# A change to a kernel

A Trainium2 kernel in raw Bass for eight cores. Each change is traced through the code before it is run; then its result is given, and at the end why.

## The inputs

From the reference program:

~~~python
kernel_name = 'mk_seq_preln_d1_jaxref_1024_7ed302'
def setup_inputs(seed: int = 0):
    np.random.seed(seed)
    _w = jnp.asarray
    def _L0_attn_setup():
        import jax, jax.numpy as jnp
        import numpy as np
        H = 16
        LN_EPS = 1e-05
        def _layernorm(x, g, b):
            mu = jnp.mean(x, axis=-1, keepdims=True)
            var = jnp.mean(jnp.square(x - mu), axis=-1, keepdims=True)
            return (x - mu) * jax.lax.rsqrt(var + LN_EPS) * g + b
        key = jax.random.key(seed)
        ks = jax.random.split(key, 4)
        B, T, D = (32, 1024, 1024)
        s = 1.0 / np.sqrt(D)
        return {'x': jax.random.normal(ks[0], (B, T, D), dtype=jnp.float32), 'ln_g': jnp.ones((D,), jnp.float32), 'ln_b': jnp.zeros((D,), jnp.float32), 'Wq': jax.random.normal(ks[1], (D, D), dtype=jnp.float32) * s, 'bq': jnp.zeros((D,), jnp.float32), 'Wk': jax.random.normal(ks[2], (D, D), dtype=jnp.float32) * s, 'bk': jnp.zeros((D,), jnp.float32), 'Wv': jax.random.normal(ks[3], (D, D), dtype=jnp.float32) * s, 'bv': jnp.zeros((D,), jnp.float32)}
    _L0_attn_in = _L0_attn_setup()
    def _L0_ffn_setup():
        import jax, jax.numpy as jnp
        import numpy as np
        DIM = 1024
        HIDDEN = 3072
        SCALE = 1.0 / 127.0
        def _dequant(w_int, dtype):
            return w_int.astype(dtype) * jnp.asarray(SCALE, dtype)
        key = jax.random.key(seed)
        k_x, k_g, k_u, k_d = jax.random.split(key, 4)
        x = jax.random.normal(k_x, (4, 2048, DIM), dtype=jnp.float32)
        w_gate = jax.random.randint(k_g, (HIDDEN, DIM), -127, 128, dtype=jnp.int32)
        w_up = jax.random.randint(k_u, (HIDDEN, DIM), -127, 128, dtype=jnp.int32)
        w_down = jax.random.randint(k_d, (DIM, HIDDEN), -127, 128, dtype=jnp.int32)
        return {'x': x, 'w_gate': w_gate, 'w_up': w_up, 'w_down': w_down}
    _L0_ffn_in = _L0_ffn_setup()
    _d = {
        "L0_attn_x": _L0_attn_in["x"],
        "L0_attn_ln_g": _L0_attn_in["ln_g"],
        "L0_attn_ln_b": _L0_attn_in["ln_b"],
        "L0_attn_Wq": _L0_attn_in["Wq"],
        "L0_attn_bq": _L0_attn_in["bq"],
        "L0_attn_Wk": _L0_attn_in["Wk"],
        "L0_attn_bk": _L0_attn_in["bk"],
        "L0_attn_Wv": _L0_attn_in["Wv"],
        "L0_attn_bv": _L0_attn_in["bv"],
        "L0_ffn_w_gate": _L0_ffn_in["w_gate"],
        "L0_ffn_w_up": _L0_ffn_in["w_up"],
        "L0_ffn_w_down": _L0_ffn_in["w_down"],
    }
    _x0 = _d["L0_attn_x"]
    _d["L0_attn_x"] = jax.random.normal(jax.random.fold_in(jax.random.key(seed), 1), (16, 2048, 1024), dtype=_x0.dtype)
    del _x0
    return _d
~~~

## The kernel

This version passes the check below. Parts that the changes do not touch are left out, as marked.

~~~python
import numpy as np
import concourse.bass as bass
import concourse.mybir as mybir
from concourse.bass_utils import run_bass_kernel_spmd
F32 = mybir.dt.float32
BF16 = mybir.dt.bfloat16
I32 = mybir.dt.int32
AF = mybir.ActivationFunctionType
AX = mybir.AxisListType
OP = mybir.AluOpType
NCORES = 8
T = 2048
D = 1024
HID = 3072
NSEQ = 2
TOK = NSEQ * T
NCH = TOK // 128
CPS = T // 128
NDT = D // 128
NHC = HID // 128
NBLK = TOK // 512
NPAIR = NHC // 2
NSB = TOK // 1024
EPS = 1e-5
QS = 1.0 / 127.0
KB = 1024
SEQ = (3, 2, 6, 1, 5, 4, 7)
BANK = {3: "P", 2: "Q", 1: "R", 5: "P", 4: "Q", 7: "R", 6: "T"}
ASUM = {1: (11, 22, OP.add), 2: (21, 22, OP.add), 5: (11, 12, OP.add),
        6: (21, 11, OP.subtract), 7: (12, 22, OP.subtract)}
BSUM = {1: (11, 22, OP.add), 3: (12, 22, OP.subtract), 4: (21, 11, OP.subtract),
        6: (11, 12, OP.add), 7: (21, 22, OP.add)}
APLAIN = {3: 11, 4: 22}
BPLAIN = {2: 11, 5: 22}
APLACE = {1: 0, 2: 1, 5: 2, 6: 3, 7: 4, 3: 5, 4: 6}
BPLACE = {1: 0, 3: 1, 4: 2, 6: 3, 7: 4, 2: 5, 5: 6}
WBLOCK = {11: 5, 22: 6, 12: 7, 21: 8}
class Prog:
    ENGINES = ("sync", "gpsimd", "vector", "scalar", "tensor")
    SIGNAL = {"tensor": "te", "vector": "dv", "scalar": "ac", "gpsimd": "po"}
    def __init__(self, nc):
        self.nc = nc
        self.queue = {e: [] for e in self.ENGINES}
        self.count = {}
        self.handle = {}
        for name in self.SIGNAL.values():
            self._sem(name)
    def _sem(self, name):
        if name not in self.handle:
            self.handle[name] = self.nc.semaphore(name).__enter__()
            self.count[name] = 0
        return self.handle[name]
    def _bump(self, name, by):
        h = self._sem(name)
        self.count[name] += by
        return h, (name, self.count[name])
    def op(self, eng, fn, *after, signal=True):
        if not signal:
            self.queue[eng].append((_flat(after), fn, None, 0))
            return None
        h, tok = self._bump(self.SIGNAL[eng], 1)
        self.queue[eng].append((_flat(after), fn, h, 1))
        return tok
    def dma(self, eng, sem, out, in_, *after):
        h, tok = self._bump("d_" + sem, 16)
        self.queue[eng].append((_flat(after), lambda e: e.dma_start(out=out, in_=in_), h, 16))
        return tok
    def bump_dma(self, name):
        return self._bump("d_" + name, 16)
    def put(self, eng, fn, h, after):
        self.queue[eng].append((_flat(after), fn, h, 16))
    def emit(self, block):
        def run(e, eng):
            passed = {}
            own = self.SIGNAL.get(eng)
            for after, fn, h, by in self.queue[eng]:
# ... lines 77 to 82 left out
                if h is not None:
                    inst.then_inc(h, by)
        block.sync(lambda e: run(e, "sync"))
        block.gpsimd(lambda e: run(e, "gpsimd"))
        block.vector(lambda e: run(e, "vector"))
        block.scalar(lambda e: run(e, "scalar"))
        block.tensor(lambda e: run(e, "tensor"))
def _flat(tokens):
    out = []
    for t in tokens:
        if t is None:
            continue
        if not isinstance(t, tuple) or not isinstance(t[0], str):
            out.extend(_flat(t))
        else:
            out.append(t)
    return out
class Slots:
    def __init__(self, n):
        self.n = n
        self.free = [[] for _ in range(n)]
def build():
    nc = bass.Bass("TRN2", target_bir_lowering=False)
    def din(name, shape, dt=F32):
        return nc.dram_tensor(name, shape, dt, kind="ExternalInput").ap()
    def scratch(name, shape, dt):
        return nc.dram_tensor(name, shape, dt, kind="Internal").ap()
# ... lines 110 to 115 left out
    bv_in = din("bv", [D])
    wgu_in = din("wgu", [NPAIR, 2, 128, 4 * 512], I32)
    wd_in = din("wd", [NPAIR, 128, 4 * 512], I32)
    ident_in = din("ident", [128, 128])
    out_hbm = nc.dram_tensor("out", [TOK, D], F32, kind="ExternalOutput").ap()
    s_wgu = scratch("s_wgu", [NPAIR, 2, 128, 7 * 512], BF16)
    s_wd = scratch("s_wd", [7, 128, NPAIR, 512], BF16)
    s_xT = scratch("s_xT", [NCH, 128, 2 * D], BF16)
    s_n = scratch("s_n", [NSB, 7, 4, 128, D], BF16)
    s_g = scratch("s_g", [NCH // 2, 4, 128, NPAIR, 128], F32)
    s_k = scratch("s_k", [TOK, D], F32)
    s_qT = scratch("s_qT", [NDT, 128, TOK], F32)
    s_h = scratch("s_h", [TOK, D], F32)
    s_m = scratch("s_m", [NSEQ, D], F32)
    arena = nc.alloc_sbuf_tensor("arena", [128, 207 * KB], mybir.dt.uint8)
    base = nc.lookup_mloc(arena).addr
    def A(name, shape, dt, kb):
        return nc.alloc_sbuf_tensor_at(name, shape, dt, offset=base + int(kb * KB)).ap()
    ident = A("ident_f", [128, 128], F32, 0)
    ones = A("ones", [128, 128], F32, 0.5)
# ... lines 136 to 141 left out
    bq_in_col = A("bq_in_col", [128, NDT], F32, 3.6875)
    mcol = A("mcol", [128, NSEQ, NDT], F32, 3.75)
    rk = A("rk", [128, NSEQ, NDT], F32, 3.875)
    bst = A("bst", [128, 2, 12], F32, 4)
    rq = A("rq", [128, 2, 16], F32, 4.25)
    mrow = A("mrow", [NDT, NSEQ, 128], F32, 4.5)
    att = A("att", [128, NSEQ, NDT, 130], F32, 8)
    x0 = A("x0", [128, 2, D], F32, 16.5)
    t0 = A("t0", [128, D], F32, 24.5)
    hl0 = A("hl0", [128, 2, D], BF16, 28.5)
    kst = A("kst", [128, 2, D], F32, 32.5)
    kmax = A("kmax", [128, NSEQ, D], F32, 40.5)
    ek = A("ek", [128, 2, D], F32, 32.5)
    vs = A("vs", [128, 2, D], F32, 40.5)
    esum = A("esum", [128, D], F32, 48.5)
    qc = A("qc", [128, 2, NDT, 128], F32, 24.5)
    rb = A("rb", [128, D], F32, 32.5)
    yt = A("yt", [128, D], F32, 36.5)
    yhl = A("yhl", [128, 2, D], BF16, 36.5)
    yT = [A(f"yT{i}", [128, 2, NDT, 128], BF16, kb) for i, kb in enumerate((20.5, 28.5))]
    ty = A("ty", [128, D], F32, 40.5)
    nb = A("nb", [128, 4, 512], F32, 44.5)
    nsum = A("nsum", [128, 2, 512], F32, 116.5)
    npr_kept = A("npr", [128, 2, 2, 512], BF16, 120.5)
    npr_q = A("npr_q", [128, 2, 2, 512], BF16, 124.5)
    npr_f = A("npr_f", [128, 2, 2, 512], BF16, 192.5)
    wb = [A(f"wb{i}", [128, 9, 512], BF16, kb) for i, kb in enumerate((160.5, 169.5, 16.5))]
    wsl = [A(f"w{i}", [128, 2, NDT, D], BF16, 52.5 + 32 * i) for i in range(2)]
    stage = A("stage", [128, 2, D], F32, 116.5)
    acc = A("acc", [128, D], F32, 124.5)
    xt = A("xt", [128, 8, 2, NDT, 128], BF16, 128.5)
    x1 = A("x1", [128, 2, D], F32, 160.5)
    wkst = A("wkst", [128, NDT, D], F32, 84.5)
    t1 = A("t1", [128, D], F32, 168.5)
    hl1 = A("hl1", [128, 2, D], BF16, 172.5)
    bk_bc = A("bk_bc", [128, D], F32, 176.5)
    bv_bc = A("bv_bc", [128, D], F32, 180.5)
    m_bc = A("m_bc", [128, NSEQ, D], F32, 184.5)
    kl = A("kl", [128, 3, D], F32, 192.5)
    qs = A("qs", [128, 3, 512], F32, 192.5)
    nx = [A(f"nx{i}", [128, 4, 2, 4, 128], BF16, kb) for i, kb in
          enumerate((160.5, 168.5, 176.5, 184.5, 84.5, 92.5, 100.5, 66.5, 74.5, 128.5))]
    ring = [A(f"ring{i}", [128, 7, 4, 128], BF16, kb) for i, kb in enumerate((108.5, 198.5, 52.5, 59.5))]
    hf = A("hf", [128, 4, 512], F32, 136.5)
    ps = A("ps", [128, 2, 3, 512], F32, 144.5)
    gt = [A(f"gt{i}", [128, 512], F32, kb) for i, kb in enumerate((124.5, 126.5, 156.5, 158.5))]
    hb = A("hb", [128, 4, NPAIR, 128], F32, 16.5)
    hsum = [A(f"hsum{i}", [128, NPAIR, 128], F32, kb) for i, kb in enumerate((192.5, 160.5))]
    hring = [A(f"hr{i}", [128, NPAIR, 2, 128], BF16, kb)
             for i, kb in enumerate((8, 116.5, 128.5, 74.5, 198.5, 108.5, 66.5))]
    wdn = [A(f"wdn{i}", [128, NPAIR, 512], BF16, kb)
           for i, kb in enumerate((40.5, 168.5, 180.5, 84.5, 96.5, 52.5, 136.5))]
    h1 = [A(f"h1{i}", [128, D], F32, kb) for i, kb in enumerate((80.5, 124.5))]
    ost = [A(f"ost{i}", [128, 512], F32, kb) for i, kb in enumerate((134.5, 166.5, 156.5, 158.5))]
    def xbuf(i):
        return x0[:, i, :] if i < 2 else x1[:, i - 2, :]
    pb = [nc.alloc_psum_tensor(f"pb{i}", [128, 512], F32).ap() for i in range(8)]
    pbb = [pb[6 + v].bitcast(BF16) for v in range(2)]
    P = Prog(nc)
    pfree = [[] for _ in range(8)]
    turn = [0]
    def next_bank():
        i = turn[0] % 4
        turn[0] += 1
        return i
    def mm(out, lhsT, rhs, start, stop, *after, signal=False):
        return P.op("tensor", lambda e: e.matmul(out, lhsT, rhs, start=start, stop=stop,
                                                 skip_group_check=True), *after, signal=signal)
    def group(pairs, *after, bank=None, every=0, step=None):
        i = next_bank() if bank is None else bank
        tok = None
        for n, (lhsT, rhs) in enumerate(pairs):
            last = n == len(pairs) - 1
            tok = mm(pb[i], lhsT, rhs, n == 0, last, *((list(after) + pfree[i]) if n == 0 else ()),
                     signal=last)
            if step and (n + 1) % every == 0:
                step()
        return i, tok
    def dve(fn, *after):
        return P.op("vector", fn, *after)
    def act(fn, *after):
        return P.op("scalar", fn, *after)
    def pool(fn, *after):
        return P.op("gpsimd", fn, *after)
    xs = Slots(4)
    xtok = {}
    def load_x(c, i):
        xtok[c] = P.dma("sync", f"x{i}", xbuf(i), x_in[c * 128:(c + 1) * 128, :], xs.free[i])
    load_x(0, 0)
    c_id = P.dma("gpsimd", "c0", ident, ident_in[:, :])
# ... lines 232 to 235 left out
    def moments(src, dst, i, *after):
        a = dve(lambda e: e.bn_stats(out=bst[:, i, 0:6], in_=src[:, 0:512]), *after, bfree[i])
        b = dve(lambda e: e.bn_stats(out=bst[:, i, 6:12], in_=src[:, 512:1024]))
        g = dve(lambda e: e.bn_aggr(out=dst[:, 0:2],
                                    in_=bst[:, i, :].rearrange("p (g x) -> p g x", x=6)), a, b)
        bfree[i] = [g]
        return g
    def stats(c, i):
        s = st[:, c, :]
        g = moments(xbuf(i), s, c % 2, xtok[c])
        dve(lambda e: e.tensor_scalar_add(out=s[:, 2:3], in0=s[:, 1:2], scalar1=EPS), g)
        v = dve(lambda e: e.tensor_scalar(out=s[:, 3:4], in0=s[:, 1:2], scalar1=1.0 + EPS,
                                          scalar2=EPS * EPS, op0=OP.mult, op1=OP.add))
        r = act(lambda e: e.activation(out=s[:, 4:6], in_=s[:, 2:4], func=AF.Sqrt), v)
        q = dve(lambda e: e.reciprocal(out=s[:, 6:8], in_=s[:, 4:6]), r)
        n = dve(lambda e: e.tensor_scalar(out=s[:, 8:10], in0=s[:, 6:8], scalar1=s[:, 0:1],
                                          scalar2=-1.0, op0=OP.mult, op1=OP.mult), q)
        o = dve(lambda e: e.tensor_scalar_add(out=s[:, 10:11], in0=s[:, 6:7], scalar1=1.0))
        return n, o
# ... lines 255 to 258 left out
    def normal(src, scale, shift, j, *after):
        t, hl = tbuf[j], hlbuf[j]
        a = act(lambda e: e.activation(out=t, in_=src, func=AF.Identity, bias=shift, scale=scale),
                *after, tfree[j])
        b = act(lambda e: e.copy(hl[:, 0], t), a, hlfree[j])
        d = dve(lambda e: e.tensor_sub(out=hl[:, 1], in0=t, in1=hl[:, 0]), b, hlfree[j])
        tfree[j] = [d]
        return a, (b, d)
    def turned(j, ready, i, *after):
        hl = hlbuf[j]
        h, tok = P.bump_dma(f"tr{i}")
        P.put("sync", lambda e: e.dma_start_transpose(out=xt[:, i].rearrange("p v a b -> p (v a) b"),
                                                      in_=hl.rearrange("p v d -> p (v d)")),
              h, [ready, *after])
        hlfree[j] = [tok]
        return [tok]
    def turned_first(j, ready, i):
        hl = hlbuf[j]
        out = []
# ... lines 278 to 291 left out
    def weight_pair(w, slot, k, buf, ld):
        hi = act(lambda e: e.activation(out=wsl[slot][:, 0, k, :], in_=buf, func=AF.Copy,
                                        scale=g_col[:, k:k + 1]), ld, c_g, wfree[slot])
        lo = dve(lambda e: e.scalar_tensor_tensor(out=wsl[slot][:, 1, k, :], in0=buf,
                                                  scalar=g_col[:, k:k + 1], in1=wsl[slot][:, 0, k, :],
                                                  op0=OP.mult, op1=OP.subtract), hi)
        wtok[w].append(lo)
    def weight_sum(w, k, buf, ld):
        if k == 0:
            a = dve(lambda e: e.tensor_scalar_mul(out=acc, in0=buf, scalar1=b_col[:, 0:1]),
                    ld, c_b, accfree)
        else:
            a = dve(lambda e: e.scalar_tensor_tensor(out=acc, in0=buf, scalar=b_col[:, k:k + 1],
                                                     in1=acc, op0=OP.mult, op1=OP.add),
                    ld, wsum[w])
        wsum[w] = a
    def weight_tile(w, slot, k):
        i = nst[0] % 2
        nst[0] += 1
        buf = stage[:, i, :]
        ld = P.dma("sync", f"stg{i}", buf, w_in[w][k], stg.free[i])
        weight_sum(w, k, buf, ld)
        weight_pair(w, slot, k, buf, ld)
        stg.free[i] = [wtok[w][-1]]
# ... lines 316 to 330 left out
    def bias_col(w):
        nonlocal accfree
        ld = P.dma("sync", "bqc", bq_in_col, bq_in[:, :])
        i = next_bank()
        for k in range(NDT):
            tok = mm(pb[i][:, k:k + 1], acc[:, k * 128:(k + 1) * 128], ones[:, 0:1], True, True,
                     *((wsum[w], pfree[i]) if k == 0 else ()), signal=k == NDT - 1)
        m = dve(lambda e: e.tensor_add(out=bq_col, in0=bq_in_col, in1=pb[i][:, 0:NDT]), tok, ld)
        pfree[i] = [m]
        accfree = [tok]
        return m
    def project(w, slot, tile, h, *after, bank=None):
        hs = slice(h * 512, (h + 1) * 512)
        pairs = []
        for k in range(NDT):
            for a, b in ((0, 0), (0, 1), (1, 0)):
                pairs.append((tile[:, a, k, :], wsl[slot][:, b, k, hs]))
        return group(pairs, wtok[w][-1], *after, bank=bank)
# ... lines 349 to 353 left out
    NPIECE = 3 * NPAIR
    def piece_load(n):
        i = n % 3
        src = wgu_in[n // 2, n % 2] if n < 2 * NPAIR else wd_in[n - 2 * NPAIR]
        wbl[n] = P.dma("gpsimd", f"wb{i}", wb[i][:, 5:9, :].rearrange("p a b -> p (a b)"), src, wbs.free[i])
    def piece_sum(n):
        buf = wb[n % 3]
        sums, place = (ASUM, APLACE) if n < 2 * NPAIR else (BSUM, BPLACE)
        wbsum[n] = [dve(lambda e, m=m, a=a, b=b, op=op: e.tensor_tensor(
            out=buf[:, place[m], :], in0=buf[:, WBLOCK[a], :], in1=buf[:, WBLOCK[b], :], op=op),
            wbl[n], wbs.free[n % 3]) for m, (a, b, op) in sums.items()]
    def piece_store(n):
        i = n % 3
        if n < 2 * NPAIR:
            t = P.dma("sync", f"wbs{i}", s_wgu[n // 2, n % 2], wb[i][:, 0:7, :].rearrange("p a b -> p (a b)"),
                      wbsum[n])
            wgu_st[n] = t
        else:
            t = P.dma("sync", f"wbs{i}", s_wd[:, :, n - 2 * NPAIR, :].transpose([1, 0, 2]), wb[i][:, 0:7, :],
                      wbsum[n])
            wd_st[n - 2 * NPAIR] = t
        wbs.free[i] = [t]
# ... lines 376 to 381 left out
    def load_k(c):
        i = c % 3
        klk[c] = P.dma("sync", f"kl{i}", kl[:, i, :], s_k[c * 128:(c + 1) * 128, :], kstore[c], kls.free[i])
    def load_xt(n, c):
        i = n % 8
        xready[c] = [P.dma("sync", f"xl{i}", xt[:, i].rearrange("p v a b -> p (v a b)"), s_xT[c],
                           xstore[c], xts.free[i])]
# ... lines 389 to 396 left out
    def prep_a(c):
        sready[c] = stats(c, c % 4)
    def prep_b(c):
        s = st[:, c, :]
        a, nready[c] = normal(xbuf(c % 4), s[:, 7:8], s[:, 9:10], c % 2, sready[c][0])
        xs.free[c % 4] = [a]
    def prep_c(c):
        i = c % 8
        xready[c] = turned(c % 2, nready[c], i, xts.free[i]) if c else turned_first(0, nready[c], i)
        xstore[c] = P.dma("gpsimd", f"xst{i}", s_xT[c],
                          xt[:, i].rearrange("p v a b -> p (v a b)"), xready[c])
# ... lines 408 to 423 left out
    def max_row(s):
        tr = P.op("tensor", lambda e: e.transpose(pb[6][0:NDT, 0:128], mcol[:, s, :], ident),
                  mcols[s], pfree[6])
        m = dve(lambda e: e.tensor_copy(out=mrow[:, s, :], in_=pb[6][0:NDT, 0:128]), tr)
        pfree[6] = [m]
        d = P.dma("sync", f"mst{s}", s_m[s].rearrange("(k p) -> k p", p=128), mrow[:, s, :], m)
        mbc[s] = P.dma("sync", f"mld{s}", m_bc[:, s, :], s_m[s].partition_broadcast(128), d)
# ... lines 431 to 523 left out
    def exps(c):
        nonlocal estok, esfree
        s, i, j = c // CPS, c % 3, c % 2
        a = dve(lambda e: e.tensor_sub(out=kl[:, i, :], in0=kl[:, i, :], in1=m_bc[:, s, :]),
                klk[c], mbc[s])
        b = act(lambda e: e.activation(out=ek[:, j, :], in_=kl[:, i, :], func=AF.Exp), a, ekfree[j])
        kls.free[i] = [b]
        if c % CPS == 0:
            estok = pool(lambda e: e.tensor_copy(out=esum, in_=ek[:, j, :]), b, esfree)
        else:
            estok = pool(lambda e: e.tensor_add(out=esum, in0=esum, in1=ek[:, j, :]), b, estok)
        ekready[c] = (b, estok)
# ... lines 536 to 549 left out
    def sums_done(s):
        nonlocal esfree
        i = next_bank()
        for p in range(NDT):
            tok = mm(pb[i][:, p:p + 1], esum[:, p * 128:(p + 1) * 128], ones[:, 0:1], True, True,
                     *((estok, c_ones, pfree[i]) if p == 0 else ()), signal=p == NDT - 1)
        esfree = [tok]
        r = dve(lambda e: e.reciprocal(out=rk[:, s, :], in_=pb[i][:, 0:NDT]), tok)
        pfree[i] = [r]
        rkready[s] = r
    def attend_done(s, last):
# ... lines 561 to 563 left out
        for n in range(2):
            for q in range(2):
                ps = slice(64 * q, 64 * q + 64)
                m = dve(lambda e, n=n, q=q, ps=ps: e.tensor_tensor(
# ... lines 568 to 570 left out
                    op=OP.mult), r, last, c_att)
                out.append(m)
            pfree[b0 + n] = [out[-2], out[-1]]
        attready[s] = out
# ... lines 575 to 580 left out
    for c in range(NCH):
# ... lines 582 to 587 left out
        for h in range(2):
            hs = slice(h * 512, (h + 1) * 512)
            pi, tok = project("v", 1, xt[:, i], h, xready[c])
            if c == 0 and h == 0:
                max_columns(1)
                vfree = [[mready[0], mready[1]], [mready[0], mready[1]]]
            if c == 0 and h == 1:
                max_row(1)
            m = dve(lambda e, pi=pi, hs=hs, c=c: e.tensor_add(
                out=vs[:, c % 2, hs], in0=pb[pi], in1=bv_bc[:, hs]), tok, c_bv, vfree[c % 2])
            pfree[pi] = [m]
            ev.append(m)
            if h == 0 and c > 0:
                attend(c - 1)
            if h == 0 and (c + 1) % CPS == 0:
                sums_done(c // CPS)
            if h == 0 and c + 1 < NCH:
                exps(c + 1)
        vready[c] = ev
# ... lines 607 to 613 left out
        for n in range(max(c, 2 * c - 28), max(c + 1, 2 * c - 26)):
            if n + 1 < NPIECE:
                piece_load(n + 1)
            piece_sum(n)
            if n > 0:
                piece_store(n - 1)
    piece_store(NPIECE - 1)
    attend(NCH - 1)
    vlast = tok
    klast3 = list(kls.free[0]) + list(kls.free[1]) + list(kls.free[2])
    vend = [vlast, vready[NCH - 1], klast3]
    qstore = {}
    hstore = {}
    qcs = Slots(2)
    qcl = {}
    rbfree = []
    ytfree = []
    tyfree = []
    nbfree = []
    rbtok = {}
    yparts = {}
    yorder = [8 * b + 4 * h + j for b in range(NSB) for j in range(4) for h in range(2)]
    ystart = [attready[1], ekready[NCH - 1][1], vend, wbs.free]
    ysl = {c: n % 2 for n, c in enumerate(yorder)}
    nstore = {}
    nbtok = {}
    nsfree = [[ystart], [ystart]]
    npfree = [[ystart], [ystart], [ystart], [ystart]]
    nmade = {}
    yTfree = [[], []]
    yTtok = [None, None]
    nlow = {}
    nhigh = {}
    def y_fetch(c):
        i = 0
        extra = ystart if c in yorder[:2] else []
        xtok[c] = P.dma("sync", f"x{i}", x0[:, 0, :], x_in[c * 128:(c + 1) * 128, :], xs.free[0], extra)
        qcl[c] = P.dma("sync", f"qc{i}", qc[:, i], s_qT[:, :, c * 128:(c + 1) * 128].transpose([1, 0, 2]),
                       [qstore[(k, c // 4)] for k in range(NDT)], qcs.free[i], extra)
    def y_base(c):
        nonlocal rbfree
        i = 0
        rbtok[c] = act(lambda e: e.activation(out=rb, in_=x0[:, i, :], func=AF.Identity,
                                              bias=st[:, c, 8:9], scale=st[:, c, 10:11]),
                       xtok[c], sready[c], rbfree, ystart if c == yorder[0] else [])
        xs.free[i] = [rbtok[c]]
    def y_part(c, n):
        nonlocal ytfree
        s, i = c // CPS, 0
        b = 6 + n % 2
        heads = range(3 * n, min(3 * n + 3, NDT))
        m_ = len(heads)
        for j, p in enumerate(heads):
            tok = mm(pb[b][:, j * 130:(j + 1) * 130], qc[:, i, p, :], att[:, s, p, :], j == 0, True,
                     *((qcl[c], attready[s], pfree[b]) if j == 0 else ()), signal=j == m_ - 1)
        r = rq[:, n % 2, 0:2 * m_]
        src = pb[b][:, 0:130 * m_].rearrange("p (a b) -> p a b", b=130)
        a = dve(lambda e: e.reciprocal(out=r.rearrange("p (a b) -> p a b", b=2), in_=src[:, :, 128:130]), tok)
        m = dve(lambda e: e.tensor_tensor(
            out=yt[:, 384 * n:384 * n + 128 * m_].rearrange("p (a l) -> p a l", l=64),
            in0=src[:, :, 0:128].rearrange("p a (h l) -> p a h l", l=64),
            in1=r.rearrange("p (a b) -> p a b", b=2).unsqueeze(3).to_broadcast([128, m_, 2, 64]),
            op=OP.mult), a, ytfree)
        pfree[b] = [m]
        yparts.setdefault(c, []).append(m)
        if n == 2:
            qcs.free[i] = [tok]
    ytok = {}
    def y_sum(c):
        nonlocal ytfree
        m = pool(lambda e: e.tensor_add(out=rb, in0=rb, in1=yt), yparts[c], rbtok[c])
        ytfree = [m]
        ytok[c] = m
    def y_var(c):
        s = st3[:, c, :]
        g = moments(rb, s, ysl[c], ytok[c])
        ytok[c] = dve(lambda e: e.tensor_scalar_add(out=s[:, 2:3], in0=s[:, 1:2], scalar1=EPS), g)
    def y_root(c):
        s = st3[:, c, :]
        hstore[c] = P.dma("sync", "hst", s_h[c * 128:(c + 1) * 128, :], rb, ytok[c])
        ytok[c] = act(lambda e: e.activation(out=s[:, 3:4], in_=s[:, 2:3], func=AF.Sqrt), ytok[c])
    def y_scale(c):
        s = st3[:, c, :]
        q = dve(lambda e: e.reciprocal(out=s[:, 4:5], in_=s[:, 3:4]), ytok[c])
        ytok[c] = dve(lambda e: e.tensor_scalar(out=s[:, 5:6], in0=s[:, 4:5], scalar1=s[:, 0:1],
                                                scalar2=-1.0, op0=OP.mult, op1=OP.mult), q)
    def y_norm(c):
        nonlocal rbfree
        s = st3[:, c, :]
        a = act(lambda e: e.activation(out=ty, in_=rb, func=AF.Identity, bias=s[:, 5:6], scale=s[:, 4:5]),
                ytok[c], tyfree)
        ytok[c] = act(lambda e: e.copy(yhl[:, 0], ty), a, ytfree)
        rbfree = [a, hstore[c]]
    def y_low(c):
        nonlocal tyfree
        ytok[c] = dve(lambda e: e.tensor_sub(out=yhl[:, 1], in0=ty, in1=yhl[:, 0]), ytok[c], ytfree)
        tyfree = [ytok[c]]
    def y_turn(c):
        nonlocal ytfree
        half = c % 8 // 4
        h, tok = P.bump_dma(f"yT{half}")
        P.put("sync", lambda e: e.dma_start_transpose(out=yT[half].rearrange("p v a b -> p (v a) b"),
                                                      in_=yhl.rearrange("p v d -> p (v d)")),
              h, [ytok[c], *yTfree[half], ystart])
        ytfree = [tok]
        ytok[c] = tok
    def y_blocks(c):
        half = c % 8 // 4
        m = dve(lambda e: e.tensor_add(out=nb[:, 2 * half:2 * half + 2, :].rearrange("p h t -> p (h t)"),
                                       in0=yT[half][:, 0].rearrange("p a b -> p (a b)"),
                                       in1=yT[half][:, 1].rearrange("p a b -> p (a b)")), ytok[c], nbfree)
        nbtok[half] = m
        yTtok[half] = ytok[c]
        yTfree[half] = [m]
    nblock = {11: 0, 21: 1, 12: 2, 22: 3}
    def pair_buffer(b, n):
        if n % 4 < 2:
            return npr_kept[:, n % 4]
        return (npr_q if b == 0 else npr_f)[:, n % 4 - 2]
    def y_product(b, j, n):
        nonlocal nbfree
        if n > 2:
            k = n - 3
            if SEQ[k] in BSUM:
                nstore[(b, k, j)] = P.dma("sync", f"npr{k % 4}", s_n[b, k, j],
                                          pair_buffer(b, k).rearrange("p v t -> p (v t)"), nlow[k])
                npfree[k % 4] = [nstore[(b, k, j)]]
            else:
                half = BPLAIN[SEQ[k]] // 10 - 1
                nstore[(b, k, j)] = P.dma(
                    "sync", f"npl{half}", s_n[b, k, j].rearrange("p (v a t) -> p v a t", v=2, a=4),
                    yT[half][:, :, 4 * half:4 * half + 4, :], yTtok[half])
                yTfree[half].append(nstore[(b, k, j)])
        if 1 < n < 9 and SEQ[n - 2] in BSUM:
            k_ = n - 2
            whole, ready = nmade[k_]
            dst = pair_buffer(b, k_)
            nlow[k_] = dve(lambda e: e.tensor_sub(out=dst[:, 1, :], in0=whole, in1=dst[:, 0, :]),
                           nhigh[k_], ready, npfree[k_ % 4])
            nsfree[k_ % 2] = [nlow[k_], nhigh[k_]]
            nbfree = [nlow[k_], nhigh[k_]]
        if 0 < n < 8 and SEQ[n - 1] in BSUM:
            part, made = nmade[n - 1]
            top = pair_buffer(b, n - 1)
            nhigh[n - 1] = act(lambda e: e.copy(top[:, 0, :], part), made, npfree[(n - 1) % 4])
        if n < 7 and SEQ[n] in BSUM:
            x, y, op = BSUM[SEQ[n]]
            src = nsum[:, n % 2, :]
            ready = dve(lambda e: e.tensor_tensor(out=src, in0=nb[:, nblock[x], :], in1=nb[:, nblock[y], :],
                                                  op=op), list(nbtok.values()), nsfree[n % 2])
            nmade[n] = (src, ready)
    def y_steps(b):
        out = []
        sums = []
        for n, c in enumerate(yorder[8 * b:8 * b + 8]):
            g = 8 * b + n
            nxt = yorder[g + 1] if g + 1 < NCH else None
            def base(c=c):
                if c != yorder[0]:
                    y_base(c)
            def end(c=c, nxt=nxt):
                y_part(c, 2)
                if nxt is not None:
                    y_fetch(nxt)
            def nothing():
                pass
            chunk = [lambda c=c: y_part(c, 0), base, lambda c=c: y_part(c, 1), end, lambda c=c: y_sum(c),
                     nothing, nothing, lambda c=c: y_var(c), nothing, lambda c=c: y_root(c),
                     lambda c=c: y_scale(c), lambda c=c: y_norm(c), nothing, lambda c=c: y_low(c),
                     lambda c=c: y_turn(c), nothing, nothing, lambda c=c: y_blocks(c)]
            if sums:
                for f in chunk[:-1]:
                    out.append(f)
                    if sums:
                        out.append(sums.pop(0))
                out.append(chunk[-1])
            else:
                out += chunk
            if n % 2 == 1:
                sums = [lambda j=n // 2, m=m: y_product(b, j, m) for m in range(10)]
        for f in sums:
            out += [f, nothing]
        return out
    class Steps:
        def __init__(self, steps, calls):
            self.steps, self.calls, self.done, self.turn = steps, calls, 0, 0
        def __call__(self):
            self.turn += 1
            upto = min(len(self.steps), len(self.steps) * self.turn // self.calls)
            while self.done < upto:
                self.steps[self.done]()
                self.done += 1
    rfree = [[vend], [vend], [], []]
    rld = {}
    def load_ring(n):
        i = n % 4
        k = n % (2 * NPAIR)
        rld[n] = P.dma("sync", f"ring{i}", ring[i].rearrange("p m a b -> p (m a b)"), s_wgu[k // 2, k % 2],
                       wgu_st[k], rfree[i])
    nxfree = [[vend, wbs.free] for _ in range(7)] + [[], [], []]
    nxld = {}
    def load_nx(b, n):
        i = (7 * b + n) % 10
        nxld[(b, n)] = P.dma("sync", f"nx{i}", nx[i].rearrange("p j v a t -> p j (v a t)"),
                             s_n[b, n].transpose([1, 0, 2]), [nstore[(b, n, j)] for j in range(4)], nxfree[i])
    qfree = [[klast3] for _ in range(3)]
    nq = 0
    def load_q_block(b):
        for j in range(4):
            load_xt(64 + 4 * b + j, 4 * b + j)
    load_q_block(1)
    fill = None
    for b in range(NBLK):
# ... lines 827 to 829 left out
        for k in range(NDT):
            es = slice(k * 128, (k + 1) * 128)
            pairs = []
            for d in range(NDT):
                for a, v in ((0, 0), (0, 1), (1, 0)):
                    pairs.append((wsl[0][:, a, d, es], xt[:, s0:s0 + 4, v, d, :]))
            if b == 1 and k == 4:
                y_fetch(yorder[0])
                y_base(yorder[0])
            pi, tok = group(pairs, wtok["q"][-1], [xready[4 * b + j] for j in range(4)], every=6, step=fill)
            i = nq % 3
            nq += 1
            m = act(lambda e, pi=pi, i=i, k=k: e.activation(out=qs[:, i, :], in_=pb[pi], func=AF.Exp,
                                                            bias=bq_col[:, k:k + 1]), tok, c_bq, qfree[i])
            pfree[pi] = [m]
# ... lines 845 to 850 left out
    qlast = tok
    rfree[2] = [qlast]
    rfree[3] = [qlast]
    for i in range(7, 10):
        nxfree[i] = [qlast]
    load_ring(0)
    load_ring(1)
# ... lines 858 to 862 left out
    psfree = [[qlast, qfree], [qlast, qfree]]
    def strassen(k, pairs_of, after_of, use12, use21, use11, use22, step):
        s3, s2, s1 = ps[:, k, 0, :], ps[:, k, 1, :], ps[:, k, 2, :]
        free = psfree[k]
        bank, tok, kept = {}, {}, {}
        for m in SEQ:
            r = BANK[m]
            first = r not in bank
            if first:
                bank[r] = bank6[0] % 6
                bank6[0] += 1
            i = bank[r]
            pairs = pairs_of(m)
            for n, (lhsT, rhs) in enumerate(pairs):
                last = n == len(pairs) - 1
                t = mm(pb[i], lhsT, rhs, first and n == 0, last,
                       *((after_of(m), pfree[i] if first else kept[r]) if n == 0 else ()), signal=last)
            tok[m] = t
            if m == 3:
                kept[r] = act(lambda e, i=i: e.copy(s3, pb[i]), t, free)
            elif m == 2:
                kept[r] = act(lambda e, i=i: e.copy(s2, pb[i]), t, free)
                diff = pool(lambda e: e.tensor_sub(out=s3, in0=s3, in1=s2), kept["P"], kept["Q"])
            elif m == 1:
                kept[r] = act(lambda e, i=i: e.copy(s1, pb[i]), t, free)
                both = pool(lambda e: e.tensor_add(out=s1, in0=s1, in1=s3), kept["R"], diff)
            elif m == 5:
                p_read = use12(i, t)
                c = dve(lambda e, i=bank["T"]: e.tensor_add(out=s1, in0=pb[i], in1=s1), tok[6], both)
                pfree[bank["T"]] = [c]
                u22 = use22(s1, c)
            elif m == 4:
                a = dve(lambda e, i=i: e.tensor_add(out=s2, in0=pb[i], in1=s3), t, diff)
                q_read = use21(i, [t, a])
                b = dve(lambda e, j=bank["P"]: e.tensor_sub(out=s2, in0=s2, in1=pb[j]), a, tok[5], p_read)
                pfree[bank["P"]] = [p_read, b]
                pfree[i] = [q_read, a]
            elif m == 7:
                c = dve(lambda e, i=i: e.tensor_add(out=s2, in0=pb[i], in1=s2), t, b)
                pfree[i] = [c]
                u11 = use11(s2, c)
            step(m, t)
        psfree[k] = [u11, u22, a, both]
    hblock = {11: 0, 12: 1, 21: 2, 22: 3}
    pending = []
    hffree = [[] for _ in range(4)]
# ... lines 909 to 913 left out
    def store_hidden(b, p, q, tok):
        gstore[(b, q)] = P.dma("sync", f"hf{q}", s_g[4 * b:4 * b + 4, q, :, p, :].transpose([1, 0, 2]),
                               hf[:, q, :].rearrange("p (j t) -> p j t", t=128), tok)
        hffree[q] = [gstore[(b, q)]]
# ... lines 918 to 920 left out
    hsfree = [[], []]
    hrfree = [[] for _ in range(7)]
    hready = {}
    hmade = {}
    NHS = 7 * (NCH // 2)
    hlast = {11: 4, 21: 2, 12: 6, 22: 6}
    def load_down(n, *after):
        wdl[n] = P.dma("sync", f"wdn{n}", wdn[n].rearrange("p a b -> p (a b)"),
                       s_wd[BPLACE[SEQ[n]]].rearrange("p a b -> p (a b)"), list(wd_st.values()), *after)
    def load_hb(j, x):
        q = hblock[x]
        hbl[(j, x)] = P.dma("sync", f"hb{q}", hb[:, q].rearrange("p a t -> p (a t)"),
                            s_g[j, q].rearrange("p a t -> p (a t)"), gstore[(j // 4, q)], hbfree[q])
    def hidden_total(n):
        j, k = divmod(n, 7)
        m = SEQ[k]
        if m in ASUM:
            x, y, op = ASUM[m]
            src = hsum[n % 2]
            ready = dve(lambda e: e.tensor_tensor(out=src, in0=hb[:, hblock[x]], in1=hb[:, hblock[y]], op=op),
                        hbl[(j, x)], hbl[(j, y)], hsfree[n % 2])
            used = (x, y)
        else:
            x = APLAIN[m]
            src = hb[:, hblock[x]]
            ready = hbl[(j, x)]
            used = (x,)
        hi = act(lambda e: e.copy(hring[n % 7][:, :, 0, :], src), ready, hrfree[n % 7])
        hmade[n] = (src, ready, hi, used)
    def hidden_rest(n):
        j, k = divmod(n, 7)
        src, ready, hi, used = hmade[n]
        lo = dve(lambda e: e.tensor_sub(out=hring[n % 7][:, :, 1, :], in0=src, in1=hring[n % 7][:, :, 0, :]),
                 hi, ready, hrfree[n % 7])
        hready[n] = lo
        if SEQ[k] in ASUM:
            hsfree[n % 2] = [lo]
        for x in hblock:
            if x in used:
                hbfree[hblock[x]] = [lo, ready, hi]
            if hlast[x] == k and j + 1 < NCH // 2:
                load_hb(j + 1, x)
    for b in range(NSB):
        fill = Steps(y_steps(b + 1), 153) if b + 1 < NSB else None
        if b == NSB - 1:
            yend = [nsfree, npfree, yTfree, nbfree, tyfree, ytfree, rbfree, qcs.free, xs.free]
            for q in range(4):
                hbfree[q] = yend
            for i, x in ((0, None), (1, None), (2, 9), (3, 8)):
                hrfree[i] = [yend, [] if x is None else nxfree[x]]
            hsfree = [[qfree], nxfree[0]]
            for x in hblock:
                load_hb(0, x)
            load_down(0, yend)
        for p in range(NPAIR):
            n = (b * NPAIR + p) * 2
            gtok = {}
            htok = {}
            def operands(n):
                return lambda m, b=b: [(ring[n % 4][:, APLACE[m], k, :], nx[(7 * b + SEQ.index(m)) % 10][:, :, v, k, :])
                                  for k in range(4) for v in range(2)]
            def silu(q, t, src, *after):
                gtok[q] = act(lambda e: e.activation(out=gt[q], in_=src, func=AF.Silu, scale=QS), t, gtfree[q],
                              *after)
                return gtok[q]
            def gated(q, t, src):
                htok[q] = dve(lambda e: e.scalar_tensor_tensor(
                    out=hf[:, q, :], in0=src, scalar=QS, in1=gt[q], op0=OP.mult, op1=OP.mult),
                    t, gtok[q], hffree[q])
                gtfree[q] = [htok[q]]
                return htok[q]
            def step(m, t):
                lastmm[0] = t
                while pending and m != 7:
                    pending.pop(0)()
                if fill:
                    fill()
                k = SEQ.index(m)
                if p == NPAIR - 1 and step.u == 1:
                    nxfree[(7 * b + k) % 10] = [t]
                    if 3 <= k + 3 < 7 and b + 1 < NSB:
                        load_nx(b + 1, k + 3)
                    if b == NSB - 1 and k in (1, 2, 4, 5):
                        load_down({1: 1, 2: 2, 4: 3, 5: 4}[k], nxfree[(7 * b + k - 1) % 10],
                                  nxfree[(7 * b + k) % 10])
                if p == NPAIR - 1 and step.u == 0 and k < 3 and b + 1 < NSB:
                    load_nx(b + 1, k)
                if b == NSB - 1 and step.u == 1 and p >= NPAIR - 5 and k in (2, 5):
                    n = p - (NPAIR - 5)
                    if n == 4:
                        hrfree[4] = rfree[1]
                    (hidden_total if k == 2 else hidden_rest)(n)
            for u, use in enumerate((silu, gated)):
                step.u = u
                strassen(u, operands(n + u), lambda m, n=n + u: (rld[n], nxld[(b, SEQ.index(m))]),
                         lambda i, t: use(2, t, pb[i]), lambda i, t: use(1, t, pb[i]),
                         lambda src, t: use(0, t, src), lambda src, t: use(3, t, src), step)
                rfree[(n + u) % 4] = [lastmm[0]]
                if n + u + 4 < 2 * NPAIR * NSB:
                    load_ring(n + u + 4)
            for q in (2, 3, 1, 0):
                pending.append(lambda b=b, p=p, q=q, tok=htok[q]: store_hidden(b, p, q, tok))
    while pending:
        pending.pop(0)()
    hend = [lastmm[0], hffree, gtfree, psfree]
    hrfree[5] = [rfree[0]]
    hrfree[6] = [nxfree[7]]
    h1free = [[hend, nxfree[8]], [hend]]
    h1ld = {}
    ofree = [hend, [hend, nxfree[0]], hend, hend]
    outs = []
    def load_h1(j):
        for h in range(2):
            c = 8 * (j // 4) + 4 * h + j % 4
            h1ld[(j, h)] = P.dma("sync", f"h1{h}", h1[h], s_h[c * 128:(c + 1) * 128, :], hstore[c], h1free[h])
    load_h1(0)
    hidden_total(5)
    def store_out(q, c, ws, m):
        o = P.dma("sync", f"out{q}", out_hbm[c * 128:(c + 1) * 128, ws], ost[q], m)
        ofree[q] = [o]
        outs.append(o)
    for j in range(NCH // 2):
        last = []
        def write(q, t, src, j=j):
            h, w = q // 2, q % 2
            c = 8 * (j // 4) + 4 * h + j % 4
            ws = slice(w * 512, (w + 1) * 512)
            m = dve(lambda e: e.scalar_tensor_tensor(out=ost[q], in0=src, scalar=QS, in1=h1[h][:, ws],
                                                     op0=OP.mult, op1=OP.add), t, h1ld[(j, h)], ofree[q])
            pending.append(lambda: store_out(q, c, ws, m))
            last.append(m)
            return m
        def step(m, t, j=j):
            n = 7 * j + SEQ.index(m)
            hrfree[n % 7] = [t]
            if n in (1, 2):
                load_down(n + 4, hend)
            while pending and m in (3, 4):
                pending.pop(0)()
            if n + 6 < NHS:
                hidden_total(n + 6)
            if n + 5 < NHS:
                hidden_rest(n + 5)
        strassen(1, lambda m, j=j: [(hring[SEQ.index(m)][:, p, v, :], wdn[SEQ.index(m)][:, p, :])
                                    for p in range(NPAIR) for v in range(2)],
                 lambda m, j=j: (hready[7 * j + SEQ.index(m)], wdl[SEQ.index(m)]),
                 lambda i, t: write(1, t, pb[i]), lambda i, t: write(2, t, pb[i]),
                 lambda src, t: write(0, t, src), lambda src, t: write(3, t, src), step)
        for h in range(2):
            h1free[h] = last
        if j + 1 < NCH // 2:
            load_h1(j + 1)
    while pending:
        pending.pop(0)()
    P.op("sync", lambda e: e.nop(), outs, signal=False)
    with nc.Block() as block:
        P.emit(block)
    return nc
_NC_CACHE = {}
def kernel(**inputs):
    def arr(name, dt=np.float32):
        return np.asarray(inputs[name], dtype=dt)
    x = np.ascontiguousarray(arr("L0_attn_x"))
    B = x.shape[0]
# ... lines 1085 to 1088 left out
    def cols(v):
        return np.ascontiguousarray(v.reshape(NDT, 128).T)
    def wt(name):
        return np.ascontiguousarray(arr(name).T).reshape(NDT, 128, D)
    def blocks(w):
        w = w.reshape(2, NPAIR, 128, 2, 4, 128).transpose(0, 3, 1, 5, 4, 2)
        return np.stack([w[0, 0], w[1, 1], w[0, 1], w[1, 0]], axis=2)
    gu = np.stack([blocks(arr("L0_ffn_w_gate", np.int32)), blocks(arr("L0_ffn_w_up", np.int32))], axis=1)
    wd = arr("L0_ffn_w_down", np.int32).T.reshape(2, NPAIR, 128, 2, 512)
    wd = np.stack([wd[0, :, :, 0], wd[1, :, :, 1], wd[0, :, :, 1], wd[1, :, :, 0]], axis=2)
    common = {
# ... lines 1100 to 1106 left out
        "bv": arr("L0_attn_bv"),
        "wgu": np.ascontiguousarray(gu).reshape(NPAIR, 2, 128, 4 * 512),
        "wd": np.ascontiguousarray(wd).reshape(NPAIR, 128, 4 * 512),
        "ident": np.eye(128, dtype=np.float32),
    }
    in_maps = []
    for c in range(NCORES):
        m = dict(common)
        m["x"] = np.ascontiguousarray(x[c * per:(c + 1) * per].reshape(per * x.shape[1], x.shape[2]))
        in_maps.append(m)
    res = run_bass_kernel_spmd(nc, in_maps, core_ids=list(range(NCORES)))
    out = np.concatenate([np.asarray(r["out"]) for r in res.results], axis=0)
    return out.reshape(B, x.shape[1], x.shape[2])
~~~

## The check

Each version is built for the chip and then run in the instruction-level simulator with its race detector on. The run must end, and the outputs must be finite and agree with the reference within bounds. A version can fail by a data race, a semaphore race, a deadlock, NaN or inf, wrong values, a read of memory that it has not written, or a refusal by the build. The simulator fills memory that was never written with NaN and refuses most reads of bytes that still belong to an earlier tile.

## Change 1, to the kernel above

~~~diff
--- before.py
+++ after.py
@@ -157,7 +157,7 @@
     qc = A("qc", [128, 2, NDT, 128], F32, 24.5)
     rb = A("rb", [128, D], F32, 32.5)
     yt = A("yt", [128, D], F32, 36.5)
-    yhl = A("yhl", [128, 2, D], BF16, 36.5)
+    yhl = [A(f"yhl{v}", [128, D], BF16, kb) for v, kb in enumerate((114.5, 5.5))]
     yT = [A(f"yT{i}", [128, 2, NDT, 128], BF16, kb) for i, kb in enumerate((20.5, 28.5))]
     ty = A("ty", [128, D], F32, 40.5)
     nb = A("nb", [128, 4, 512], F32, 44.5)
@@ -180,8 +180,8 @@
     kl = A("kl", [128, 3, D], F32, 192.5)
     qs = A("qs", [128, 3, 512], F32, 192.5)
     nx = [A(f"nx{i}", [128, 4, 2, 4, 128], BF16, kb) for i, kb in
-          enumerate((160.5, 168.5, 176.5, 184.5, 84.5, 92.5, 100.5, 66.5, 74.5, 128.5))]
-    ring = [A(f"ring{i}", [128, 7, 4, 128], BF16, kb) for i, kb in enumerate((108.5, 198.5, 52.5, 59.5))]
+          enumerate((160.5, 168.5, 176.5, 184.5, 98.5, 106.5, 198.5, 66.5, 74.5, 128.5))]
+    ring = [A(f"ring{i}", [128, 7, 4, 128], BF16, kb) for i, kb in enumerate((84.5, 91.5, 52.5, 59.5))]
     hf = A("hf", [128, 4, 512], F32, 136.5)
     ps = A("ps", [128, 2, 3, 512], F32, 144.5)
     gt = [A(f"gt{i}", [128, 512], F32, kb) for i, kb in enumerate((124.5, 126.5, 156.5, 158.5))]
@@ -190,7 +190,7 @@
     hring = [A(f"hr{i}", [128, NPAIR, 2, 128], BF16, kb)
              for i, kb in enumerate((8, 116.5, 128.5, 74.5, 198.5, 108.5, 66.5))]
     wdn = [A(f"wdn{i}", [128, NPAIR, 512], BF16, kb)
-           for i, kb in enumerate((40.5, 168.5, 180.5, 84.5, 96.5, 52.5, 136.5))]
+           for i, kb in enumerate((40.5, 84.5, 168.5, 180.5, 96.5, 52.5, 136.5))]
     h1 = [A(f"h1{i}", [128, D], F32, kb) for i, kb in enumerate((80.5, 124.5))]
     ost = [A(f"ost{i}", [128, 512], F32, kb) for i, kb in enumerate((134.5, 166.5, 156.5, 158.5))]
     def xbuf(i):
@@ -629,6 +629,8 @@
     rbfree = []
     ytfree = []
     tyfree = []
+    yhlfree = [[], []]
+    yturned = {}
     nbfree = []
     rbtok = {}
     yparts = {}
@@ -702,28 +704,33 @@
         s = st3[:, c, :]
         a = act(lambda e: e.activation(out=ty, in_=rb, func=AF.Identity, bias=s[:, 5:6], scale=s[:, 4:5]),
                 ytok[c], tyfree)
-        ytok[c] = act(lambda e: e.copy(yhl[:, 0], ty), a, ytfree)
+        ytok[c] = [a, act(lambda e: e.copy(yhl[0], ty), a, yhlfree[0],
+                          ystart if c == yorder[0] else [])]
         rbfree = [a, hstore[c]]
+    def y_turn(c, v, ready):
+        half = c % 8 // 4
+        h, tok = P.bump_dma(f"yT{half}")
+        P.put("sync", lambda e: e.dma_start_transpose(out=yT[half][:, v], in_=yhl[v]),
+              h, [ready, *yTfree[half], ystart])
+        yhlfree[v] = [tok]
+        return tok
+    def y_high(c):
+        yturned[c] = [y_turn(c, 0, ytok[c])]
     def y_low(c):
         nonlocal tyfree
-        ytok[c] = dve(lambda e: e.tensor_sub(out=yhl[:, 1], in0=ty, in1=yhl[:, 0]), ytok[c], ytfree)
-        tyfree = [ytok[c]]
-    def y_turn(c):
-        nonlocal ytfree
-        half = c % 8 // 4
-        h, tok = P.bump_dma(f"yT{half}")
-        P.put("sync", lambda e: e.dma_start_transpose(out=yT[half].rearrange("p v a b -> p (v a) b"),
-                                                      in_=yhl.rearrange("p v d -> p (v d)")),
-              h, [ytok[c], *yTfree[half], ystart])
-        ytfree = [tok]
-        ytok[c] = tok
+        low = dve(lambda e: e.tensor_sub(out=yhl[1], in0=ty, in1=yhl[0]), ytok[c], yhlfree[1])
+        tyfree = [low]
+        yhlfree[0] = [yhlfree[0], low]
+        ytok[c] = low
+    def y_down(c):
+        yturned[c].append(y_turn(c, 1, ytok[c]))
     def y_blocks(c):
         half = c % 8 // 4
         m = dve(lambda e: e.tensor_add(out=nb[:, 2 * half:2 * half + 2, :].rearrange("p h t -> p (h t)"),
                                        in0=yT[half][:, 0].rearrange("p a b -> p (a b)"),
-                                       in1=yT[half][:, 1].rearrange("p a b -> p (a b)")), ytok[c], nbfree)
+                                       in1=yT[half][:, 1].rearrange("p a b -> p (a b)")), yturned[c], nbfree)
         nbtok[half] = m
-        yTtok[half] = ytok[c]
+        yTtok[half] = yturned[c]
         yTfree[half] = [m]
     nblock = {11: 0, 21: 1, 12: 2, 22: 3}
     def pair_buffer(b, n):
@@ -764,7 +771,6 @@
             nmade[n] = (src, ready)
     def y_steps(b):
         out = []
-        sums = []
         for n, c in enumerate(yorder[8 * b:8 * b + 8]):
             g = 8 * b + n
             nxt = yorder[g + 1] if g + 1 < NCH else None
@@ -777,22 +783,24 @@
                     y_fetch(nxt)
             def nothing():
                 pass
-            chunk = [lambda c=c: y_part(c, 0), base, lambda c=c: y_part(c, 1), end, lambda c=c: y_sum(c),
-                     nothing, nothing, lambda c=c: y_var(c), nothing, lambda c=c: y_root(c),
-                     lambda c=c: y_scale(c), lambda c=c: y_norm(c), nothing, lambda c=c: y_low(c),
-                     lambda c=c: y_turn(c), nothing, nothing, lambda c=c: y_blocks(c)]
-            if sums:
-                for f in chunk[:-1]:
-                    out.append(f)
+            chunk = [lambda c=c: y_part(c, 0), base, lambda c=c: y_part(c, 1)]
+            if n > 0:
+                chunk.append(lambda c=yorder[g - 1]: y_blocks(c))
+            rest = [end, lambda c=c: y_sum(c), nothing, nothing, lambda c=c: y_var(c), nothing,
+                    lambda c=c: y_root(c), lambda c=c: y_scale(c), lambda c=c: y_norm(c), nothing,
+                    lambda c=c: y_high(c), lambda c=c: y_low(c), lambda c=c: y_down(c)]
+            out += chunk
+            if n > 0 and n % 2 == 0:
+                sums = [lambda j=n // 2 - 1, m=m: y_product(b, j, m) for m in range(10)]
+                for f in rest:
                     if sums:
                         out.append(sums.pop(0))
-                out.append(chunk[-1])
+                    out.append(f)
             else:
-                out += chunk
-            if n % 2 == 1:
-                sums = [lambda j=n // 2, m=m: y_product(b, j, m) for m in range(10)]
-        for f in sums:
-            out += [f, nothing]
+                out += rest
+        out += [nothing, nothing, nothing, nothing, lambda c=yorder[8 * b + 7]: y_blocks(c)]
+        for m in range(10):
+            out += [lambda m=m: y_product(b, 3, m), nothing]
         return out
     class Steps:
         def __init__(self, steps, calls):
@@ -969,10 +977,11 @@
             for i, x in ((0, None), (1, None), (2, 9), (3, 8)):
                 hrfree[i] = [yend, [] if x is None else nxfree[x]]
             hsfree = [[qfree], nxfree[0]]
-            for x in hblock:
-                load_hb(0, x)
-            load_down(0, yend)
         for p in range(NPAIR):
+            if b == NSB - 1 and p == 3:
+                for x in hblock:
+                    load_hb(0, x)
+                load_down(0, yend)
             n = (b * NPAIR + p) * 2
             gtok = {}
             htok = {}
@@ -1000,16 +1009,18 @@
                     nxfree[(7 * b + k) % 10] = [t]
                     if 3 <= k + 3 < 7 and b + 1 < NSB:
                         load_nx(b + 1, k + 3)
-                    if b == NSB - 1 and k in (1, 2, 4, 5):
-                        load_down({1: 1, 2: 2, 4: 3, 5: 4}[k], nxfree[(7 * b + k - 1) % 10],
-                                  nxfree[(7 * b + k) % 10])
+                    if b == NSB - 1 and k in (1, 2, 4):
+                        load_down({1: 2, 2: 3, 4: 4}[k], nxfree[(7 * b + k - 1) % 10],
+                                  nxfree[(7 * b + k) % 10], rfree[1])
                 if p == NPAIR - 1 and step.u == 0 and k < 3 and b + 1 < NSB:
                     load_nx(b + 1, k)
-                if b == NSB - 1 and step.u == 1 and p >= NPAIR - 5 and k in (2, 5):
-                    n = p - (NPAIR - 5)
-                    if n == 4:
-                        hrfree[4] = rfree[1]
-                    (hidden_total if k == 2 else hidden_rest)(n)
+                if b == NSB - 1 and p == NPAIR - 1 and step.u == 0 and k == 0:
+                    load_down(1, rfree[0], rfree[1])
+                if b == NSB - 1 and step.u == 1 and NPAIR - 5 <= p < NPAIR - 1 and k in (2, 5):
+                    (hidden_total if k == 2 else hidden_rest)(p - (NPAIR - 5))
+                if b == NSB - 1 and step.u == 1 and p == NPAIR - 1 and k == 6:
+                    hrfree[4] = nxfree[6]
+                    hidden_total(4)
             for u, use in enumerate((silu, gated)):
                 step.u = u
                 strassen(u, operands(n + u), lambda m, n=n + u: (rld[n], nxld[(b, SEQ.index(m))]),
@@ -1023,7 +1034,7 @@
     while pending:
         pending.pop(0)()
     hend = [lastmm[0], hffree, gtfree, psfree]
-    hrfree[5] = [rfree[0]]
+    hrfree[5] = [nxfree[5]]
     hrfree[6] = [nxfree[7]]
     h1free = [[hend, nxfree[8]], [hend]]
     h1ld = {}
@@ -1034,6 +1045,7 @@
             c = 8 * (j // 4) + 4 * h + j % 4
             h1ld[(j, h)] = P.dma("sync", f"h1{h}", h1[h], s_h[c * 128:(c + 1) * 128, :], hstore[c], h1free[h])
     load_h1(0)
+    hidden_rest(4)
     hidden_total(5)
     def store_out(q, c, ws, m):
         o = P.dma("sync", f"out{q}", out_hbm[c * 128:(c + 1) * 128, ws], ost[q], m)
~~~

### Trace

1. Hunks in order.
 - `yhl` becomes two 2 KB tiles, `yhl0` at 114.5 and `yhl1` at 5.5.
 - `nx4`, `nx5`, `nx6` move to 98.5, 106.5, 198.5; `ring0`, `ring1` move to 84.5, 91.5.
 - `wdn1`..`wdn3` move to 84.5, 168.5, 180.5; `wdn4` stays at 96.5.
 - `yhlfree` and `yturned` are new.
 - The transpose splits into `y_high` and `y_down`, both on `d_yT{half}`; `y_blocks` waits `yturned[c]`.
 - `y_steps` moves `y_blocks` into the next chunk and the products after it.
 - `load_hb(0, x)` and `load_down(0, yend)` move to p == 3 of the last superblock.
 - `load_down` triggers, `hidden_total(4)`, `hidden_rest(4)`, `hrfree[4]` and `hrfree[5]` change.

2. Space for `yhl`. `mrow` holds 2·128·4 = 1 KB from 4.5, ending at 5.5; `att` starts at 8. So 5.5-7.5 is empty among the printed tiles. `yhl0`, 114.5-116.5, lies in `wsl[1]`, `wkst` and nothing later: `nx5` ends at 114.5, `nsum` begins at 116.5. Its first write, `act(lambda e: e.copy(yhl[0], ty), a, yhlfree[0], ystart ...)`, waits `ystart`, which contains `vend` and hence the last V matmul.

3. Space for `nx` and `ring`. `nx` is 4·2·4·128·2 = 8192 bytes, `ring` 7·4·128·2 = 7168. Thus ring0 84.5-91.5, ring1 91.5-98.5, nx4 98.5-106.5, nx5 106.5-114.5: adjacent without overlap. Their initial waits hold `vend`, and Q uses only `wsl[0]`. nx6 is 198.5-206.5, within 207. It meets `kl` (192.5-204.5), whose readers are `klast3` inside `vend`; `qs` ends at 198.5 and `npr_f` at 196.5.

4. Do the two transposes overwrite `yhl` or `yT` too early? For one chunk: the ACT copy writes `yhl[0]`; `y_high` issues DMA 0; `y_low` reads `yhl[0]`; `y_down` issues DMA 1. After that `yhlfree[0] = [yhlfree[0], low]` and `yhlfree[1] = [tok]`. The next copy waits the high DMA and the low subtraction; the next low waits the low DMA. `ty` is released by `low`. `yt` no longer shares bytes with `yhl`, and its one reader is `y_sum`, which leaves `ytfree = [m]`. Each transpose takes a [128, 1024] BF16 tile to [128, 8, 128], half of the old form, and both are issued from sync, so there is one transposing stream.

5. Can the shared semaphore be met by the wrong DMA? Let `d_yT0` stand at V. The high token is V+16, the low V+32. The low DMA does not wait for the high one, so both can be in flight, and the Trainium skill's DMA page warns that a partial total then does not identify which data landed.
 - `y_blocks` requires both tokens, so it proceeds only at V+32, which needs all increments of both.
 - The next chunk's ACT copy waits only V+16 for `yhl[0]`. It follows activation `a`, which waits `y_scale` of that chunk on DVE. DVE had earlier to pass `y_blocks` of the previous chunk, queued after `y_part(c, 1)`. The Trainium skill's PSUM page gives VectorE a strict FIFO. V+32 was therefore reached before this wait.
 - The next DMA on `d_yT0` comes two chunks later and waits `yTfree[0]`, which holds `y_blocks`.
 Whether `emit` folds the two tokens of `y_blocks` into one wait is in left-out lines. A separate V+16 wait would be momentarily ambiguous, though data use still waits V+32. This remains a risk, not a finding.

6. Does deferring `y_blocks` disturb products? Chunk n = 0 has no blocks. Chunk 1 traces blocks for chunk 0. Chunk 2 traces blocks for chunk 1, then products with `j = n // 2 - 1` = 0. Its `rest` has 13 entries; the ten products precede entries 0 through 9, and `y_high` is entry 10. Plain stores at m = 4 and m = 7 append to `yTfree[0]` and `yTfree[1]` before the next transposes collect them. Chunks 4 and 6 give j = 1 and 2. The tail traces blocks for chunk 7 and products for j = 3. Every j is covered, and `nbtok` has both new halves each time. `nbfree` from `nlow[6]` is set before the following `y_blocks`.

7. Pacing: old length 8·18 + 30 + 20 = 194; new 16 + 7·17 + 30 + 25 = 190. `Steps` scales by calls: call 153 falls at p = 10, before `load_nx(b + 1, 0)` at p = 11. The last 20 steps keep their form, so stores for j = 3 keep their distance from the end. The creation of the first `Steps` is left out and unchanged.

8. Late phase, b = 3. Indices (21 + k) % 10 give nx1..nx7 for k = 0..6. Ring numbers are 94, 95 at p = 11 (slots 2, 3) and 92, 93 at p = 10 (slots 0, 1). No reload follows, since 92 + 4 = 96 is not below 96.
 - `load_down(1, rfree[0], rfree[1])` at p = 11, u = 0, k = 0: wdn1 84.5-96.5 covers exactly parts of ring0 and ring1, both released at p = 10.
 - k = 1 loads wdn2 168.5-180.5 after nx1 and nx2; k = 2 loads wdn3 180.5-192.5 after nx2 and nx3.
 - k = 4 loads wdn4 96.5-108.5 after nx4, nx5 and `rfree[1]`; those are its three former owners.
 - wdn5 and wdn6 still wait `hend`. All seven numbers 0..6 are loaded.

9. Hidden ring. hr4 198.5-204.5 now sits on nx6, last read at k = 5. At k = 6 the code sets `hrfree[4] = nxfree[6]` before `hidden_total(4)`. hr5 108.5-114.5 sits on nx5 and takes `hrfree[5] = [nxfree[5]]`; wdn4 ends where it starts. hr6 on nx7 waits `nxfree[7]`. Numbers 0..3 run at p = 7..10; 4 gets its total at p = 11 and its rest before `hidden_total(5)`. In the final loop the first step calls `hidden_total(6)` and `hidden_rest(5)`, so none is skipped or repeated. `hsum[0]` for number 4 waits the rest of number 2.

10. Does moving the `hb` loads break a wait? `hbfree[q] = yend` is still set at the start of b = 3, and no fill runs afterwards. `yend` lacks `yhlfree`, but no late tile covers 114.5-116.5 or 5.5-7.5. `yT` is covered by `yTfree`, whose `y_blocks` followed both DMAs. The loads at p = 3 precede the first `hidden_total` at p = 7, and `gstore[(0, q)]` exists since b = 0.

11. Deadlock? Every token passed in the changed lines was made earlier in trace order, on queues filled in that same order, so no cycle can form. `load_hb(1, 11)` now queues behind `load_h1(0)`, whose `hend` comes from finished program parts.

12. Weighing. No fault is established. The riskiest new access is the pair of transposes counted on one `d_yT{half}`; it is closed by `y_blocks` waiting `yturned[c]`, both tokens, ahead of the DVE work that releases the next copy. The remaining doubt is how unseen `emit` handles the lower token. The forecast is a pass.

Verdict before the run: it passes the check (chance of passing: 75 in 100).

### Result

The version failed with a semaphore race.

~~~text
SemaphoreRace: DVE (I-5175) waits for semaphore $168 d_yT0 >= 16, which can be met by SP (I-790) (incremented it to 16) and also by SP (I-792) (incremented it to 32): on hardware the wait may pass after either.
~~~

## Trying a fix

The message says that DVE's wait `d_yT0 >= 16` can be met by SP I-790 or by SP I-792, whose increments take the count to 16 and 32. `y_turn` counts both halves of a chunk on `d_yT{half}`: `y_high` gets 16, `y_down` gets 32, and nothing orders the second DMA after the first. `y_blocks` waits both tokens, so `emit`, left out, likely issues the wait for 16 separately. Step 5 saw this ambiguity but judged the wait for 32 to close it; it does not make the wait for 16 unambiguous. The ACT copy has the same slip: it waits the high token through `yhlfree[0]`. One cure is to give each transpose its own count. Let the semaphore name carry `v`.

~~~diff
--- before.py
+++ after.py
@@ -710,5 +710,5 @@
     def y_turn(c, v, ready):
         half = c % 8 // 4
-        h, tok = P.bump_dma(f"yT{half}")
+        h, tok = P.bump_dma(f"yT{half}{v}")
         P.put("sync", lambda e: e.dma_start_transpose(out=yT[half][:, v], in_=yhl[v]),
               h, [ready, *yTfree[half], ystart])
~~~

Four names `d_yT{half}{v}` replace two. Each next increment on one name comes two chunks later and waits `yTfree[half]`, which holds the `y_blocks` that waited the earlier count; its source write also follows the ACT or DVE waits on `yhlfree`. Two more semaphores are needed, and $168 leaves likely room below 256. The remaining risk is a later fault that this early stop hid, in the moved tiles or in left-out lines around 5.5. A pass is likely. Chance of passing: 84 in 100.

The patched version passed the check.

The run confirms separate counts for the two transposes; the patched version was not run on a chip. The patch cures the ambiguous wait, adds no order and keeps the two DMAs able to overlap. That the "ACT copy has the same slip" was not tested: by the printed order both DMAs have landed before it waits. How `emit` issues the two waits was a guess at left-out lines, marked as likely; the message bears it out for the wait for 16, since `y_blocks` is the only printed DVE work that takes the high token.

## Why change 1 failed

The rule that decides is this: an increment that a wait does not count is safe if it is ordered after that wait, or after the increments that the wait counted. The low DMA is ordered after neither. The DMA page of the Trainium skill likewise warns that two in-flight DMAs on one semaphore can fill each other's counts.

By the printed tokens a chip would keep its data. `y_blocks` also needs the total of both DMAs, and the ACT copy, which of the two DMA tokens waits only for the high one, follows DVE work queued after that `y_blocks`. Only the checker objects, provided left-out `emit` issues the wait for 32 as well as the wait for 16 that the message names; not run on a chip. On that condition the patch removes an ambiguous wait, not a loss of data. The first kernel was protected by having one transpose per chunk, and the next one on the same semaphore waits for `y_blocks`.

The trace in hindsight. Step 5 found the place and the arithmetic. It stated that both DMAs can "be in flight", cited the warning about partial totals, and then closed with "This remains a risk, not a finding". It tested only whether data could be used too early. The check also fails a wait that either of two increments with no order between them can meet, with neither known to have landed, whatever a second wait protects afterwards.

That the two tokens might be folded into one was no ground for a pass. Step 12 repeats the error in "it is closed by `y_blocks` waiting `yturned[c]`, both tokens": the second token protects the bytes but leaves the first wait ambiguous.

The patched version passed with the new places and the moved loads unchanged. The recounts in steps 3, 7, 8 and 9 stand: sizes 8192 and 7168 bytes, 194 and 190 steps, call 153 at p = 10, and nx1 to nx7.

To carry over. When one DMA is split into two on the same semaphore, check whether any wait names the intermediate total while nothing orders the second DMA's increments after that wait or after the first DMA's increments. A further wait for the final total can protect the data, yet without such an order an intermediate wait made before either DMA is known to have landed is still a semaphore race to this checker.
